# A change to a kernel

A Trainium2 kernel in raw Bass. Each change is traced through the code before it is run; then its result is given, and at the end why.

## The inputs

The reference program's inputs, by name, type and shape:

~~~text
x: float32 [3125, 32]
src: int32 [100000]
dst: int32 [100000]
edge_attr_4: float32 [100000, 4]
L0_gnn_W1: float32 [64, 64]
L0_gnn_b1: float32 [64]
L0_gnn_W2: float32 [64, 128]
L0_gnn_b2: float32 [128]
L0_gnn_W3: float32 [128, 64]
L0_gnn_b3: float32 [64]
L0_gnn_W4: float32 [64, 32]
L0_gnn_b4: float32 [32]
L2_gnn_weight: float32 [32, 32]
L2_gnn_bias: float32 [32]
L3_gnn_Wl1: float32 [32, 256]
L3_gnn_Wr1: float32 [32, 256]
L3_gnn_att1: float32 [8, 32]
L3_gnn_b1: float32 [32]
L3_gnn_g1: float32 [32]
L3_gnn_be1: float32 [32]
L3_gnn_Wl2: float32 [32, 256]
L3_gnn_Wr2: float32 [32, 256]
L3_gnn_att2: float32 [8, 32]
L3_gnn_b2: float32 [32]
L3_gnn_g2: float32 [32]
L3_gnn_be2: float32 [32]
L3_gnn_Wl3: float32 [32, 256]
L3_gnn_Wr3: float32 [32, 256]
L3_gnn_att3: float32 [8, 32]
L3_gnn_b3: float32 [32]
L3_gnn_g3: float32 [32]
L3_gnn_be3: float32 [32]
~~~

## The kernel

This version passes the check below. Parts that the changes do not touch are left out, as marked.

~~~python
from contextlib import ExitStack
import numpy as np
import concourse.bass as bass
from concourse import mybir
ALU = mybir.AluOpType
ACT = mybir.ActivationFunctionType
AX = mybir.AxisListType
F32 = mybir.dt.float32
BF16 = mybir.dt.bfloat16
I32 = mybir.dt.int32
F16 = mybir.dt.float16
P = 128
N = 3125
C = 32
E = 100000
W = -(-N // P)
LAST = N - (W - 1) * P
BLOCK = 256
BLOCKS = -(-E // BLOCK)
STEPS = -(-(BLOCKS + W - 1) // 8) * 8
SLOTS = 2 * STEPS
G = SLOTS // 8
HALF = G // 2
# ... lines 24 to 28 left out
LAYERS = 3
PIECES = 16
PIECE = 4
CHUNK = PIECES * PIECE
CHUNKS = SLOTS // CHUNK
Q = SLOTS // PIECES
LAG = 10
SPAN = 512
HALF_W = 13
FOLD = SPAN // P
GROUPS = -(-W // FOLD)
# ... lines 40 to 45 left out
TAB = C + 3 * C // 2
ZC = HC + H
HK = C + 1
# ... lines 49 to 52 left out
assert G % 4 == 0 and SLOTS % CHUNK == 0 and Q % 4 == 0 and G == 8 * CHUNKS
def build(nc, x, edge_blocks, L0, W_gcn, b_gcn, gat, out):
    with ExitStack() as ctx:
        def sb(name, shape, dt=F32):
            return ctx.enter_context(nc.sbuf_tensor(name, shape, dt))
        def sem(name):
            return ctx.enter_context(nc.semaphore(name))
        ps = ctx.enter_context(nc.psum_tensor("ps", [P, 8, 512], F32))
# ... lines 61 to 63 left out
        r_dram = nc.dram_tensor("r_dram", [STEPS, BLOCK], F16).ap()
# ... lines 65 to 80 left out
        rows = sb("rows", [P, 3, 8, TAB])
# ... lines 82 to 85 left out
        gmask = sb("gmask", [P, 2, 8, GROUPS])
        lanes = sb("lanes", [P, FOLD])
# ... lines 88 to 91 left out
        iota = sb("iota", [P, P])
# ... lines 93 to 102 left out
        wcat = [sb(f"wcat{l}", [P, 2, ZC]) for l in range(LAYERS)]
        wsum = [sb(f"wsum{l}", [P, ZC]) for l in range(LAYERS)]
        wstk = [sb(f"wstk{l}", [P, 2, C]) for l in range(LAYERS)]
        attblk = [sb(f"attblk{l}", [P, 2, 7 * H]) for l in range(LAYERS)]
        linblk = [sb(f"linblk{l}", [P, 7 * H]) for l in range(LAYERS)]
        attrow = [sb(f"attrow{l}", [P, HC]) for l in range(LAYERS)]
        brow = [sb(f"brow{l}", [P, 3, C]) for l in range(LAYERS)]
# ... lines 110 to 112 left out
        chan = [sb(f"chan{l}", [P, 3]) for l in range(LAYERS)]
# ... lines 114 to 117 left out
        state = sb("state", [1, 2, H, PIECES + 1])
        staterow = sb("staterow", [1, 2, P])
        carrycol = sb("carrycol", [P, 2])
        anyF = sb("anyF", [P, CHUNKS])
        anyR = sb("anyR", [P, CHUNKS])
        firsts = sb("firsts", [1, 2, CHUNKS])
# ... lines 124 to 130 stand in the diff
        root = sb("root", [P, 2 * C])
        lastmask = sb("lastmask", [P, 1])
        empty = sb("empty", [P, W])
        block_no = sb("block_no", [P, 4], I32)
        win = sb("win", [P, 16, W + 1])
        win_i = sb("win_i", [P, 2, W + 1], I32)
        powers = [nodecol[:, 2, :], nodecol[:, 4, :], nodecol[:, 2, :], nodecol[:, 7, :], nodecol[:, 2, :]] \
            + [bn[:, 1, 0:1]] * LAYERS + [nodecol[:, 2, :]]
# ... lines 139 to 171 left out
        grp = src
# ... lines 173 to 176 left out
        cand0 = o0[:, 1200:1200 + GROUPS * C].rearrange("p (g c) -> p g c", g=GROUPS)
        bt0 = [o0[:, 1424 + 2048 * k:1424 + 2048 * (k + 1)].bitcast(BF16).rearrange("p (k n e) -> p k n e", k=FOLD, n=8)
# ... lines 179 to 182 left out
        spanhot0 = o2[:, 5760:5760 + G * GROUPS // 2].bitcast(BF16).rearrange("p (s g) -> p s g", s=G)
        rline = [o0[:, 512 * k:512 * (k + 1)].bitcast(F16) for k in range(2)]
        bt = [o0[:, 1024 + 2048 * k:1024 + 2048 * (k + 1)].bitcast(BF16).rearrange("p (k e) -> p k e", k=FOLD)
              for k in range(2)]
        rows4 = [rows[:, 0, :, :], rows[:, 1, :, :]] + [o0[:, 5120 + 640 * k:5120 + 640 * (k + 1)].rearrange(
# ... lines 188 to 190 left out
        picked = [o2[:, 2048 + 1792 * k:2048 + 1792 * (k + 1)].rearrange("p (j g c) -> p j g c", j=8, g=GROUPS)
# ... lines 192 to 199 left out
        cand = o0[:, 2224:2224 + GROUPS * C].rearrange("p (g c) -> p g c", g=GROUPS)
        bt1 = [o0[:, 2560 + 1024 * k:2560 + 1024 * (k + 1)].bitcast(BF16).rearrange("p (k n e) -> p k n e", k=FOLD, n=4)
               for k in range(2)]
        rline1 = [T2[:, :, :].rearrange("p w c -> p (w c)")[:, 64 + 256 * k:320 + 256 * k].bitcast(F16) for k in range(2)]
        hotb = o1[:, 2560:3584].bitcast(BF16).rearrange("p (b j n) -> p b j n", b=2, j=8)
        rowparts = [rows[:, b, :, :].rearrange("p j c -> p (j c)").bitcast(BF16).rearrange("p (j c) -> p j c", j=8)
# ... lines 206 to 210 left out
        xs = o2[:, 2048:2048 + 2 * CHUNK * HK].rearrange("p (a n j c) -> p a n j c", a=2, n=8, j=8)
# ... lines 212 to 217 left out
        XT, Z, LG, PB, AG, MISC = 0, 1, 3, 4, 5, 7
# ... lines 219 to 242 left out
        rows_in3 = [sem(f"rows_in3_{b}") for b in range(3)]
# ... lines 244 to 254 left out
        x_made, xt_ready, xs_kept = sem("x_made"), sem("xt_ready"), sem("xs_kept")
# ... lines 256 to 262 left out
        pm_made, att_summed, att_added = sem("pm_made"), sem("att_summed"), sem("att_added")
# ... lines 264 to 276 left out
        r1_in = [sem(f"r1_in{b}") for b in range(2)]
        bt1_made, one_read, one_picked, one_kept = sem("bt1_made"), sem("one_read"), sem("one_picked"), sem("one_kept")
# ... lines 279 to 291 left out
        zn_summed, zn_read = sem("zn_summed"), sem("zn_read")
# ... lines 293 to 298 left out
        block = ctx.enter_context(nc.Block())
        n_gat = {3 + l: l for l in range(LAYERS)}
        def piece_of(g):
            return 4 * (g % 2) + g % 8 // 2
        def piece_slots(g):
            c, n = g // 8, piece_of(g)
# ... lines 305 to 311 stand in the diff
                if g >= 3:
                    pool.wait_ge(x0_made, g - 2)
                for j in range(7):
                    pool.indirect_dma_start(
                        rows[:, g % 3, j, :], None, table,
                        bass.IndirectOffsetOnAxis(ap=idx[:, 8 * g + j:8 * g + j + 1], axis=0)).then_inc(gathered[g % 3], 16)
        def pool_attention(pool, l):
            pool.wait_ge(table_stored, 16 * (l + 4))
            for g in range(G):
                n = l * G + g
# ... lines 322 to 328 stand in the diff
        def pool_convolution(pool, pas):
            pool.wait_ge(table_stored, 16 * (pas + 1))
            for p_, g in enumerate(PLAIN):
                at = (pas - 1) * NP + p_
                if at >= 4:
                    pool.wait_ge(plain_summed, at - 3)
# ... lines 335 to 339 left out
        def _(pool):
            pool.iota(iota[:, :], [[1, P]], 0, 0, allow_small_or_imprecise_dtypes=True).then_inc(consts_made, 1)
            pool.memset(ones[:, :], 1.0).then_inc(consts_made, 1)
            pool.wait_ge(consts_made, 2)
            pool.affine_select(ident[:, :], ones[:, :], [[-1, P]], ALU.is_equal, 0.0, 0, 1).then_inc(consts_made, 1)
            pool.iota(step4, [[P, 4]], 0, 1, allow_small_or_imprecise_dtypes=True
                      ).then_inc(consts_made, 1)
            pool.iota(lastmask[:, :], [[0, 1]], 0, 1, allow_small_or_imprecise_dtypes=True).then_inc(consts_made, 1)
            pool.iota(lane[:, :], [[0, 1]], 0, 1, allow_small_or_imprecise_dtypes=True).then_inc(consts_made, 1)
# ... lines 349 to 357 left out
            for l in range(LAYERS):
# ... lines 359 to 368 left out
        def sp_pass0(sp):
            sp.wait_ge(table_stored, 16)
            sp.wait_ge(r_stored, 128)
            def numbers_for(g):
                if g >= G:
                    return
                b = g % 2
                if g >= 2:
                    sp.wait_ge(turned_made, g - 1)
                sp.dma_start(dline[b], d_dram[4 * g:4 * g + 4, :].rearrange("a r -> (a r)").partition_broadcast(P)
                             ).then_inc(d_in[b], 16)
            def sources_for(c):
                if c >= CHUNKS:
                    return
                if c >= 2:
                    sp.wait_ge(bt0_made, FOLD * (c - 1))
                first = CHUNK * c + 7
                sp.dma_start(rline0[c % 2].rearrange("p (n e) -> p n e", n=8),
                             r_dram.rearrange("a (f e) -> (a f) e", f=2)[first:first + 57:8, :].partition_broadcast(P)
# ... lines 388 to 400 left out
            for g in range(2):
                numbers_for(g)
# ... lines 403 to 406 left out
            for g in range(G):
                numbers_for(g + 2)
# ... lines 409 to 412 left out
            for b in range(2):
                sp.wait_ge(turned_stored[b], 16 * HALF)
                sp.wait_ge(hot_stored[b], 16 * HALF)
        def sp_attention(sp, l):
# ... lines 417 to 425 left out
                                 turned_dram[8 * c + 4 * half + n // 2, :, at:at + 512]).then_inc(halves_in[b], 16)
            def hot_for(k):
                b, c, n = k % 2, k // 8, piece_of(k)
                if k >= 2:
                    sp.wait_ge(att_summed, 4 * (l * G + k - 1))
                for half in range(2):
# ... lines 432 to 454 stand in the diff
                    hot_for(u + 2 - LAG)
        def sp_convolution(sp, pas):
            sp.wait_ge(table_stored, 16 * (pas + 1))
            for d, g in enumerate(DENSE):
                at = (pas - 1) * ND + d
                b = at % 2
                if at >= 2:
                    sp.wait_ge(bt_made, FOLD * (at - 1))
                sp.dma_start(rline[b], r_dram[4 * g:4 * g + 4, :].rearrange("a r -> (a r)").partition_broadcast(P)
# ... lines 464 to 471 left out
        weights = [
# ... lines 473 to 479 left out
            (b3row[:, :], L0[5].partition_broadcast(P)), (b4row[:, :], L0[7].partition_broadcast(P)),
            (wg[:, :], W_gcn), (bgrow[:, :], b_gcn.partition_broadcast(P)),
        ]
        for l, (Wl, Wr, att, bias, gamma, beta) in enumerate(gat):
# ... lines 484 to 489 left out
            weights += [(attrow[l][:, :], flat.partition_broadcast(P))]
            weights += [(chan[l][q * C:(q + 1) * C, k:k + 1], v.rearrange("(p a) -> p a", a=1))
                        for q in range(4) for k, v in enumerate((bias, gamma, beta))]
            weights += [(brow[l][:, k, :], v.partition_broadcast(P)) for k, v in enumerate((bias, gamma, beta))]
# ... lines 494 to 496 left out
        def _(sp):
# ... lines 498 to 506 left out
            sp.wait_ge(weights_zeroed, 2 + 3 * LAYERS)
# ... lines 508 to 511 left out
            for g in range(4):
                ns = min(P, STEPS - P * g)
                sp.dma_start(r_dram[P * g:P * g + ns, :], r_half[0:ns, g, :]).then_inc(r_stored, 16)
                sp.dma_start(d_dram[P * g:P * g + ns, :], d_half[0:ns, g, :]).then_inc(r_stored, 16)
            sp_pass0(sp)
            store_table(sp, 1)
            sp_convolution(sp, 1)
            store_table(sp, 2)
            sp_convolution(sp, 2)
            for l in range(LAYERS):
                store_table(sp, 3 + l)
                if l == 0:
# ... lines 524 to 530 stand in the diff
            sp.dma_start(out[(W - 1) * P:N, :], X[0:LAST, W - 1, :]).then_inc(out_stored, 16)
            sp.wait_ge(out_stored, 32)
        def act_pass0(act):
            for s in range(G + 1):
                if s > 0:
                    act.wait_ge(h1_summed, s)
                    act.activation(h1, ps[:, 4, :], ACT.Relu, bias=bcol[:, 0:1]).then_inc(h1_made, 1)
                    act.wait_ge(h2_summed, s)
                    act.activation(h2, ps[:, 5:7, :].rearrange("p k c -> p (k c)"), ACT.Relu, bias=bcol[:, 1:2]
                                   ).then_inc(h2_made, 1)
                if s < G:
                    act.wait_ge(x0_made, s + 1)
                    act.activation(xT[:, s % 2, :], ps[:, 0, :], ACT.Copy).then_inc(xT_copied, 1)
# ... lines 544 to 551 stand in the diff
            def leaky(g, t):
                act.wait_ge(z_summed, 4 * (l * G + g) + 2 * t + 2)
                if g >= 2:
                    act.wait_ge(l_summed, 4 * (l * G + 2 * (g // 2)))
                for side in range(2):
                    act.activation(rz[g % 2][:, 2 * t + side, :], ps[:, Z + side, :], ACT.Relu).then_inc(rz_made, 1)
            def weights_of(k):
# ... lines 559 to 562 left out
                act.activation(to[:, :, :, PC:PC + H],
                               endmax.rearrange("p (j a r) -> p a j r", j=4, a=2)[:, :, :, H * n:H * n + H],
                               ACT.Copy).then_inc(pm_made, 1)
            keep(0)
            turn(0)
            for u in range(G + LAG):
                phase, done = u % 8, u // 8 - 1
                if phase == 0 and 0 <= done < CHUNKS:
                    act.wait_ge(l_summed, 4 * (l * G + 8 * done + 8))
                    act.activation(lg, ps[:, LG, :], ACT.Copy).then_inc(lg_copied, 1)
                if phase == 2 and 0 <= done < CHUNKS:
                    act.wait_ge(lasts_turned, l * CHUNKS + done + 1)
                    act.activation(endmax, ps[:, MISC, :], ACT.Copy).then_inc(endmax_copied, 1)
# ... lines 576 to 579 left out
                k = u + 1 - LAG
# ... lines 581 to 584 left out
                if phase == 1 and 0 <= done < CHUNKS:
# ... lines 586 to 592 left out
        def act_degree(act):
            for g in range(G):
# ... lines 595 to 597 left out
                for j in range(8):
                    last_ = act.activation(srchot[:, b, j, 0:P], iota[:, :], ACT.Abs, bias=src_b[:, 8 * g + j:8 * g + j + 1])
# ... lines 600 to 603 left out
        def act_small(act, n, rows_, to):
            act.wait_ge(small_turned, n + 1)
            for k in range(NT):
                c = min(512, W * P - 512 * k)
                act.activation(to[0:rows_, 512 * k:512 * k + c], ps[0:rows_, k, 0:c], ACT.Copy
                               ).then_inc(small_copied, 1)
        def act_table(act, n):
            act.wait_ge(x_given, n)
            act.activation(tab[:, :, 0:C], (T1[:, :, :] if n < 3 else X[:, :, :]), ACT.Copy).then_inc(tab_copied, 1)
# ... lines 613 to 616 left out
        def _(act):
# ... lines 618 to 623 left out
            act.wait_ge(weights_zeroed, 2 + 3 * LAYERS)
# ... lines 625 to 627 left out
            for g in range(4):
                ns = min(P, STEPS - P * g)
                act.wait_ge(slots_turned, 4 + g + 1)
                for r, to in enumerate((prevf, nextf)):
                    for hf in range(2):
                        k = 2 * r + hf
                        act.activation(to.rearrange("p (s f) -> p s f", f=2)[:, P * g:P * g + ns, hf],
                                       ps[:, 2 * g + 1, k * P:k * P + ns], ACT.Copy).then_inc(slots_copied, 1)
            act.wait_ge(lasts_found, 1)
            for q in range(PIECE):
                act.activation(spreads[1].rearrange("p (c q) r h -> p c q r h", c=CHUNKS)[:, :, q, :, :],
                               last.rearrange("p (c r q) -> p c q r", c=CHUNKS, r=PIECES)[:, :, q, :].unsqueeze(3).broadcast_to(
                                   [P, CHUNKS, PIECES, H]), ACT.Copy, scale=-BIG).then_inc(lasts_spread, 1)
            for n in range(2 * Q // 4):
# ... lines 642 to 644 left out
                act.activation(tile[:, 4 * k:4 * k + 4, :].rearrange("p g e -> p (g e)"), ps[:, n % 8, :], ACT.Copy
# ... lines 646 to 659 left out
            for to, of in ((XQ[:, 0:512], ps[:, 2, :]), (XQ[:, 512:768], ps[:, 3, 0:256]), (XQ[0:C, 768:896], ps[0:C, 3, 256:384])):
                act.activation(to, of, ACT.Copy).then_inc(xq_made, 1)
            for l in range(LAYERS):
# ... lines 663 to 667 left out
                for n in range(YT):
                    c = min(4, 2 * W - 4 * n) * P
                    act.wait_ge(y_turned, l * YT + n + 1)
                    act.activation(yT[:, 512 * n:512 * n + c], ps[:, 1 + n % 6, 0:c], ACT.Copy).then_inc(y_copied, 1)
                act.wait_ge(scaled, 2 * l + 1)
                for k, (p_, a, b) in enumerate(((P, 0, 768), (C, 768, 768 + LAST))):
# ... lines 674 to 676 left out
                if l < LAYERS - 1:
# ... lines 678 to 680 left out
            act_root(act, 5 + LAYERS)
        def pe_pass0(pe):
            def read_one(g):
                c, n = g // 8, g % 8
                pe.wait_ge(bt0_made, FOLD * (c + 1))
                if g > 0:
                    pe.wait_ge(one0_picked, g)
                for k in range(FOLD):
                    cols = len(range(k, W, FOLD)) * C
                    for s in range(3):
                        mm = pe.matmul(ps[:, 1, 0:cols], bt0[c % 2][:, k, n, :], tab0[:, k::FOLD, s * C:(s + 1) * C],
                                       start=(k == 0 and s == 0), stop=(k == FOLD - 1 and s == 2), skip_group_check=True)
                mm.then_inc(one0_read, 1)
# ... lines 694 to 737 left out
            read_one(0)
            read_one(1)
            for s in range(G + 2):
                if 0 <= s - 1 < G:
                    first_layer(s - 1)
                if s + 2 < G:
                    read_one(s + 2)
# ... lines 745 to 752 left out
        def pe_convolution(pe, pas):
            base, dbase = (pas - 1) * NP, (pas - 1) * ND
            def read(i):
                d = dbase + i // 4
                b = d % 2
                pe.wait_ge(bt_made, FOLD * (d + 1))
                if 4 * dbase + i > 1:
                    pe.wait_ge(picked_made, 4 * dbase + i - 1)
                for j in range(2):
                    at = (2 * (i % 4) + j) * P
                    for k in range(FOLD):
                        n = len(range(k, W, FOLD)) * C
                        for s in range(3):
                            mm = pe.matmul(ps[:, GB + i % 2, 224 * j:224 * j + n], bt[b][:, k, at:at + P],
                                           tabparts[:, k::FOLD, (2 + s) * C:(3 + s) * C],
                                           start=(k == 0 and s == 0), stop=(k == FOLD - 1 and s == 2),
# ... lines 769 to 806 left out
            for n, (kind, i) in enumerate(ITEMS):
# ... lines 808 to 818 left out
                pe.matmul(ps[:, DEG, 0:W], zeros[:, 0:P], zeros[:, 0:W], start=False, stop=True,
                          skip_group_check=True).then_inc(degree_summed, 1)
        def pe_attention(pe, l):
            def rows_in(g):
                b = g % 2
                pe.wait_ge(xt_ready, l * G + g)
# ... lines 825 to 837 stand in the diff
                            elif s == 0:
                                m3 = pe.matmul(ps[q:q + C, XT, j * P:(j + 1) * P], xs[:, (g // 8) % 2, g % 8, 7, 0:C],
                                               ident[:, :], start=True, stop=True)
                                m3.then_inc(x_made, 1)
                            m2 = pe.matmul(ps[q + C:q + 2 * C, XT, j * P:(j + 1) * P],
# ... lines 843 to 849 stand in the diff
                pe.wait_ge(xt_ready, l * G + g + 1)
                pe.wait_ge(rz_made, 4 * (l * G + g) + 2 * t)
                for side in range(2):
                    q = 64 * side
                    pe.matmul(ps[:, Z + side, :], wcat[l][q:q + 64, side, t * P:(t + 1) * P], xT[q:q + 64, g % 2, :],
                              start=True, stop=True).then_inc(z_summed, 1)
            def linear(pair):
# ... lines 857 to 859 left out
                for g in pair:
                    for side in range(2):
                        q, at = 64 * side, 64 * side + 32 * (g % 2)
                        pe.matmul(ps[at:at + 32, LG, :], linblk[l][q:q + 64, (3 - m) * H:(7 - m) * H],
                                  xT[q:q + 64, g % 2, :], start=(m == 0), stop=False, skip_group_check=True)
            def logits(pair):
                m = pair[0] % 8 // 2
                pe.wait_ge(rz_made, 4 * (l * G + pair[1]) + 4)
                for t in range(2):
                    for g in pair:
                        for side in range(2):
                            at = 64 * side + 32 * (g % 2)
                            pe.matmul(ps[at:at + 32, LG, :], attblk[l][:, t, (3 - m) * H:(7 - m) * H],
# ... lines 873 to 887 stand in the diff
            def self_sums(i):
                if i > 0:
                    pe.wait_ge(zn_read, l * W + 4 * i)
                for q in range(min(4, W - 4 * i)):
                    pe.matmul(ps[:, 4 + q, 0:ZC], XQ[q * C:(q + 1) * C, i * P:(i + 1) * P], wsum[l][q * C:(q + 1) * C, :],
                              start=True, stop=True).then_inc(zn_summed, 1)
            def sums_half(k, side):
                b = k % 2
                if side == 0:
                    pe.wait_ge(hot_in[b], 32 * (l * HALF + k // 2 + 1))
                    pe.wait_ge(pm_made, l * G + k + 1)
                pe.wait_ge(px_made, 2 * (l * G + k) + side + 1)
                for i in range(2):
# ... lines 901 to 908 stand in the diff
                    mm.then_inc(att_summed, 1)
# ... lines 910 to 917 stand in the diff
                ends = 0 <= done < CHUNKS
                if u < G:
                    z_half(u, 0)
                if phase == 1 and ends:
                    pe.wait_ge(carry_made, at + 1)
# ... lines 923 to 933 stand in the diff
                if 0 <= k < G:
                    sums_half(k, 0)
                if phase == 2 and ends and done > 0:
                    pe.wait_ge(fdiag_made, at + 1)
                    pe.wait_ge(endmax_copied, at + 1)
                    pe.matmul(ps[:, MISC, 0:H], ones[0:H, :], fdiag[:, :], start=True, stop=True).then_inc(fall_spread, 1)
# ... lines 940 to 945 left out
                if phase == 0 and ends:
                    pe.wait_ge(heads_made, at + 1)
                    for m, col in enumerate((upto[:, 511:512], anyF[:, done:done + 1], most_[:, 0:1],
# ... lines 949 to 952 left out
                if phase == 1 and ends:
                    pe.wait_ge(weight_made, at + 1)
                    if at > 0:
                        pe.wait_ge(px_made, 2 * (l * G + 8 * done))
                    for m in range(4):
                        mm = pe.transpose(ps[:, PB, m * P:(m + 1) * P], weight[:, m * P:(m + 1) * P], ident[:, :])
# ... lines 959 to 966 stand in the diff
                    for m in range(4):
                        mm = pe.transpose(ps[:, MISC, m * P:(m + 1) * P], lasts[:, m * P:(m + 1) * P], ident[:, :])
                    mm.then_inc(lasts_turned, 1)
        def pe_small(pe, n, src_, cols, weight, at):
            pe.wait_ge(small_asked, n + 1)
            for w in range(W):
                mm = pe.transpose(ps[0:cols, w // 4, (w % 4) * P:(w % 4 + 1) * P], src_[:, w, 0:cols], ident[:, :])
            mm.then_inc(small_turned, 1)
            pe.wait_ge(small_copied, NT * (n + 1))
            if weight is not None:
                for w in range(W):
                    mm = pe.matmul(out_at(w), at[0:cols, w * P:(w + 1) * P], weight, start=True, stop=True)
# ... lines 979 to 1024 left out
        def _(pe):
# ... lines 1026 to 1041 left out
            for n in range(2 * Q // 4):
# ... lines 1043 to 1045 left out
                if n == Q // 4:
                    pe.wait_ge(lasts_spread, PIECE)
# ... lines 1048 to 1066 left out
            for l in range(LAYERS):
                pe_attention(pe, l)
                pe_attention_out(pe, l)
        def wide(ap, cols):
            return ap.unsqueeze(2).broadcast_to([ap.shape[0], ap.shape[1], cols])
        def down(ap, k):
            return ap.unsqueeze(1).broadcast_to([ap.shape[0], k, ap.shape[1]])
        @block.vector
        def _(v):
# ... lines 1076 to 1080 left out
            def tt(o, a, b, op):
                link(v.tensor_tensor(o, a, b, op))
# ... lines 1083 to 1100 left out
            def layernorm(of):
# ... lines 1102 to 1104 left out
                tt(T2[:, :, :], of, wide(mean, C), ALU.subtract)
# ... lines 1106 to 1109 left out
                tt(X[:, :, :], T2[:, :, :], wide(var, C), ALU.mult)
            def give_table(of, first=False):
                hi, mid, lo = (tabparts[:, :, (2 + k) * C:(3 + k) * C] for k in range(3))
                if first:
# ... lines 1114 to 1132 left out
            ts(win[:, 11, 0:W], iota[:, 0:W], -float(P), 0.5, ALU.mult, ALU.add)
# ... lines 1134 to 1161 left out
            tt(cmp4, wide(step4, W), down(ends[:, 0:W], 4), ALU.is_ge)
            link(v.tensor_reduce(win4, cmp4, AX.X, ALU.add))
            tt(cmp4, cmp4, down(incr[:, 0:W], 4), ALU.mult)
# ... lines 1165 to 1178 left out
            for k in range(FOLD):
# ... lines 1180 to 1198 left out
            for r, to in enumerate((src, dstf)):
# ... lines 1200 to 1214 left out
            for q in range(PIECE):
                ts(to[:, :, q, :, :], of[:, :, q, :].unsqueeze(3).broadcast_to([P, CHUNKS, PIECES, H]), -BIG, None, ALU.mult)
            v.sem_inc(flags_spread, 1)
            stt(dloc[:, :].rearrange("p (s f) -> p s f", f=2), wide(step_win[:, 0:STEPS], 2), -float(P),
# ... lines 1219 to 1226 left out
            tt(spanhot0, wide(valid.rearrange("p (g j) -> p g j", j=8)[:, :, 7], GROUPS), down(iota[:, 0:GROUPS], G), ALU.is_equal)
# ... lines 1228 to 1237 left out
            cp(ps[:, 3, 0:P], iota[:, :])
# ... lines 1239 to 1248 left out
            def turned0(g):
# ... lines 1250 to 1254 left out
                v.tensor_scalar(turned[:, b, :], dline[b], lanes[:, 0:1], None, ALU.is_equal).then_inc(turned_made, 1)
            def hot0(g):
# ... lines 1257 to 1262 left out
                v.tensor_tensor(hot[:, b, :, :], wide(dloc[:, 8 * g:8 * g + 8], P), down(ps[:, 3, 0:P], 8),
                                ALU.is_equal).then_inc(hot_made, 1)
            def stationary0(c, k):
# ... lines 1266 to 1269 left out
                v.tensor_scalar(bt0[c % 2][:, k, :, :].rearrange("p n e -> p (n e)"), rline0[c % 2], lanes[:, k:k + 1],
                                None, ALU.is_equal).then_inc(bt0_made, 1)
            def pick0(g):
# ... lines 1273 to 1275 left out
                v.tensor_tensor(cand0, ps[:, 1, 0:GROUPS * C].rearrange("p (g c) -> p g c", g=GROUPS),
                                wide(spanhot0[:, g, :], C), ALU.mult).then_inc(one0_picked, 1)
# ... lines 1278 to 1281 left out
            def bias0(g):
# ... lines 1283 to 1285 left out
                v.tensor_tensor(h3[:, :, 0:HID], ps[:, 7, :].rearrange("p (j c) -> p j c", j=8),
                                down(b3row[:, :], 8), ALU.add).then_inc(h3_biased, 1)
                v.wait_ge(h3_biased, g + 1)
                v.tensor_scalar(h3[:, :, 0:HID], h3[:, :, 0:HID], 0.0, None, ALU.max).then_inc(h3_made, 1)
            def add0(g):
# ... lines 1291 to 1293 left out
                for k, w in enumerate(windows):
# ... lines 1295 to 1298 left out
            def prepare0(n):
# ... lines 1300 to 1306 left out
                if n == 2:
                    stt(src_b, src_a, float(P), src, ALU.mult, ALU.subtract)
                    tt(src_a, src_a, gone, ALU.add)
                if n == 3:
                    cp(slint, src)
                    ts(slint, slint, 9, None, ALU.arith_shift_right)
# ... lines 1313 to 1320 stand in the diff
                    q = n - 18
                    at = slice(q * C, (q + 1) * C)
                    cp(alike[at, :].rearrange("p (k c) -> p k c", k=4), down(ident[at, at], 4))
                if 22 <= n < 22 + LAYERS:
                    at = attblk[n - 22][:, :, 3 * H:4 * H]
                    ts(at, at, 0.8, None, ALU.mult)
            turned0(0)
            for k in range(FOLD):
# ... lines 1329 to 1346 left out
            for b in range(2):
                v.wait_ge(hot_stored[b], 16 * HALF)
# ... lines 1349 to 1354 left out
            ts(empty[:, :], count, 0.0, -BIG, ALU.is_equal, ALU.mult)
            v.wait_ge(small_summed, 1)
            tt(T1[:, :, :], wide(count, C), down(b4row[:, :], W), ALU.mult)
            for w, o in out_parts():
                tt(T1[:, w, :], T1[:, w, :], o, ALU.add)
            tt(T1[:, :, :], T1[:, :, :], wide(inv, C), ALU.mult)
# ... lines 1361 to 1365 left out
            summed = acc[:, :, GROUPS * C:(GROUPS + 1) * C]
            def gcn(pas):
                base, dbase = (pas - 1) * NP, (pas - 1) * ND
                link(v.memset(acc[:, :, 0:3 * C], 0.0))
                cp(ps[:, IOTA, 0:P], iota[:, :])
# ... lines 1371 to 1374 left out
                def add(w, cols, of, made, count):
                    at = acc[:, bass.ds(w, 1), 0:cols].rearrange("p a c -> p (a c)")
# ... lines 1377 to 1379 left out
                def stationary(d, k):
# ... lines 1381 to 1383 left out
                    if k == 0:
# ... lines 1385 to 1389 left out
                        link(v.tensor_tensor(gmask[:, b, :, :], wide(grp[:, 8 * g:8 * g + 8], GROUPS),
                                             down(iota[:, 0:GROUPS], 8), ALU.is_equal))
                    v.tensor_scalar(bt[b][:, k, :], rline[b], lanes[:, k:k + 1], None, ALU.is_equal).then_inc(bt_made, 1)
                def pick(i):
                    d, at = dbase + i // 4, 2 * (i % 4)
                    v.wait_ge(dense_read, 4 * dbase + i + 1)
                    v.tensor_tensor(picked[d % 2][:, at:at + 2, :, :],
                                    ps[:, GB + i % 2, 0:2 * GROUPS * C].rearrange("p (j g c) -> p j g c", j=2, g=GROUPS),
                                    gmask[:, d % 2, at:at + 2, :].unsqueeze(3).broadcast_to([P, 2, GROUPS, C]), ALU.mult
# ... lines 1399 to 1410 left out
                def plain_one_hot(p_):
# ... lines 1412 to 1414 left out
                    v.tensor_tensor(hotb[:, at % 2, :, :], wide(dloc[:, 8 * g:8 * g + 8], P), down(ps[:, IOTA, 0:P], 8),
                                    ALU.is_equal).then_inc(plain_hot, 1)
                def add_plain(p_):
# ... lines 1418 to 1420 left out
                    for k, w in enumerate(ws):
                        add(w, 3 * C, ps[:, at % 2, k * 3 * C:(k + 1) * 3 * C], plain_added, 4 * at + k + 1)
                def degree_groups(g):
                    if g >= 2:
                        v.wait_ge(degree_step, g - 1)
                    v.tensor_tensor(srchot[:, g % 2, :, P:P + W], wide(src_a[:, 8 * g:8 * g + 8], W),
                                    down(ps[:, IOTA, 0:W], 8), ALU.is_equal).then_inc(grp_hot, 1)
# ... lines 1428 to 1430 left out
                for k in range(FOLD):
# ... lines 1432 to 1434 left out
                for n, (kind, i) in enumerate(ITEMS):
# ... lines 1436 to 1449 left out
            tt(T1[:, :, :], X[:, :, :], wide(dis, C), ALU.mult)
# ... lines 1451 to 1454 left out
            for l in range(LAYERS):
                stt(tmp2, wcat[l][:, :, 0:HC], 0.2, down(attrow[l][:, :], 2), ALU.mult, ALU.mult)
# ... lines 1457 to 1466 left out
            tt(T1[:, :, :], summed, wide(dis, C), ALU.mult)
# ... lines 1468 to 1472 left out
            tt(T1[:, :, :], X[:, :, :], wide(out_rs, C), ALU.mult)
# ... lines 1474 to 1482 left out
            ts(first_hot[:, :], ps[:, 2, 0:CHUNKS], lane[:, 0:1], None, ALU.is_equal)
            cp(first_old[:, :], ps[:, 2, CHUNKS:2 * CHUNKS])
            for k, t in enumerate((ahead, behind)):
                link(v.memset(t[:, :, :, :], -BIG))
            gcn(2)
            tt(T1[:, :, :], summed, wide(rs, C), ALU.mult)
            v.sem_inc(small_asked, 1)
            v.wait_ge(small_summed, 2)
            for w, o in out_parts():
# ... lines 1492 to 1512 stand in the diff
            def attention(l):
                def found(k):
                    code = v.value_load(packed2[0:1, k:k + 1], min_val=0, max_val=(1 << 20) - 1)
                    return [window_of(v, code, i) for i in range(4)]
                def weigh(k, side):
                    n = piece_of(k)
# ... lines 1519 to 1526 stand in the diff
                                    xs[:, (k // 8) % 2, k % 8, 4 * side:4 * side + 4, :].unsqueeze(2).broadcast_to([P, 4, H, HK]),
                                    ALU.mult).then_inc(px_made, 1)
                def add(k, side, windows):
                    for i in range(2):
                        m = 4 * (l * G + k) + 2 * side + i
                        at = acc[:, bass.ds(windows[2 * side + i], 1), 0:PC + H].rearrange("p a c -> p (a c)")
                        v.wait_ge(att_summed, m + 1)
                        v.wait_ge(att_added, m)
                        v.tensor_tensor(at, at, ps[:, AG + i, 0:PC + H], ALU.add).then_inc(att_added, 1)
                def scan_ahead(c, first):
                    return v.tensor_tensor_scan(upto, newF[:, 4 * c:4 * c + 4, :].rearrange("p q e -> p (q e)"), lg, first,
                                                ALU.add, ALU.max)
                def scan_back(c, first):
                    return v.tensor_tensor_scan(most_[:, ::-1],
                                                newR[:, 4 * c:4 * c + 4, :].rearrange("p q e -> p (q e)")[:, ::-1],
                                                upto[:, ::-1], first, ALU.add, ALU.max)
# ... lines 1543 to 1573 left out
                for u in range(8, G + LAG):
                    phase, c, k = u % 8, u // 8 - 1, u - LAG
                    ends = 0 <= c < CHUNKS
                    if phase == 1 and ends:
                        settle(c)
                    if phase == 2 and ends and c > 0:
                        v.wait_ge(fall_spread, l * (CHUNKS - 1) + c)
                        ts(fscale[:, :], ps[:, MISC, 0:H], first_hot[:, c:c + 1], 1.0, ALU.mult, ALU.add)
                    windows = found(k) if 0 <= k < G else None
                    if phase == 2 and ends and c > 0:
                        at = acc[:, bass.ds(windows[0], 1), 0:PC].rearrange("p a (h k) -> p (a h) k", k=HK)
# ... lines 1585 to 1595 stand in the diff
                        v.wait_ge(lg_copied, l * CHUNKS + c + 1)
                        link(scan_ahead(c, -BIG))
                        scan_back(c, -BIG).then_inc(heads_made, 1)
                        if windows:
                            add(k, 0, windows)
                        pick()
                        if 0 <= k + 1 < G:
# ... lines 1603 to 1606 left out
                    elif phase == 1 and ends:
# ... lines 1608 to 1625 left out
                        if windows:
                            add(k, 1, windows)
            sizes = ((P, 0, 512), (P, 512, 768), (C, 768, 768 + LAST))
            selfsum = T2f[:, 0:4 * H].rearrange("p (w h) -> p w h", w=4)
            for l in range(LAYERS):
                give_table(X[:, :, :])
# ... lines 1632 to 1642 stand in the diff
                        stt(prodself[:, q, :], ps[:, 4 + q, 0:HC], 0.0, attrow[l][:, :], ALU.max, ALU.mult)
                        link(v.tensor_copy(lself[:, 4 * i + q, :], ps[:, 4 + q, HC:ZC]))
                        v.sem_inc(zn_read, 1)
                    if n > 0:
# ... lines 1647 to 1654 stand in the diff
                v.wait_ge(att_added, 4 * G * (l + 1))
                a, s0, s1, m = (selfcol[:, k, :, :] for k in (2, 0, 1, 3))
                tt(a, acc[:, :, PC:PC + H], wide(empty[:, :], H), ALU.add)
                tt(m, a, lself[:, :, :], ALU.max)
                tt(s0, a, m, ALU.subtract)
                tt(s1, lself[:, :, :], m, ALU.subtract)
# ... lines 1661 to 1683 left out
                for k, (p_, a, b) in enumerate(sizes):
# ... lines 1685 to 1688 left out
                    if l < LAYERS - 1:
# ... lines 1690 to 1712 left out
                for k, w in enumerate((slice(0, 16), slice(16, W))):
                    n = w.stop - w.start
                    v.wait_ge(norm_turned, 2 * l + k + 1)
                    tt(X[:, w, :], ps[:, 3 + k, 0:n * C].rearrange("p (w c) -> p w c", c=C), down(brow[l][:, 2, :], n), ALU.add)
# ... lines 1717 to 1720 left out
def kernel(**inputs):
# ... lines 1722 to 1727 left out
    def given(name, a):
        a = _np.ascontiguousarray(a)
        arrays[f"in_{name}"] = a
        return nc.dram_tensor(f"in_{name}", a.shape, _mybir.dt.from_np(a.dtype), kind="ExternalInput").ap()
# ... lines 1732 to 1734 left out
    rows = [_np.concatenate([src, _np.zeros(pad, src.dtype)]), _np.concatenate([dst, none[1:]]),
            _np.concatenate([none[:1], dst, none[1:]])[:-1], _np.concatenate([dst[1:], none])]
    blocks = _np.stack([r.reshape(BLOCKS, BLOCK) for r in rows], axis=1).reshape(BLOCKS, ROWS * BLOCK)
# ... lines 1738 to 1741 left out
    gat = [[given(f"{k}{l}", inputs[f"L3_gnn_{k}{l}"]) for k in ("Wl", "Wr", "att", "b", "g", "be")]
           for l in range(1, LAYERS + 1)]
# ... lines 1744 to 1747 left out
~~~

## The check

Each version is built for the chip and then run in the instruction-level simulator with its race detector on. The run must end, and the outputs must be finite and agree with the reference within bounds. A version can fail by a data race, a semaphore race, a deadlock, NaN or inf, wrong values, a read of memory that it has not written, or a refusal by the build. The simulator fills memory that was never written with NaN and refuses most reads of bytes that still belong to an earlier tile.

## Change 1, to the kernel above

~~~diff
--- before.py
+++ after.py
@@ -124,7 +124,7 @@
         first_hot = sb("first_hot", [P, CHUNKS])
         first_old = sb("first_old", [P, CHUNKS])
         lane = sb("lane", [P, 1])
-        spanhot = sb("spanhot", [P, HALF, GROUPS], BF16)
+        spanhot = sb("spanhot", [P, G, GROUPS], BF16)
         fall = sb("fall", [H, 1])
         fdiag = sb("fdiag", [H, H])
         fscale = sb("fscale", [P, H])
@@ -305,7 +305,7 @@
             return [CHUNK * c + PIECE * n + j for j in range(4)] + [CHUNK * c + CHUNK // 2 + PIECE * n + j for j in range(4)]
         def rows_there(l, g):
             n = l * G + g
-            return rows_in3[n % 2], 16 * sum(8 - k % 2 for k in range(n % 2, n + 1, 2))
+            return rows_in3[n % 2], 16 * 7 * (n // 2 + 1)
         def pool_edges(pool):
             pool.wait_ge(table_stored, 16)
             for g in range(G):
@@ -322,7 +322,7 @@
                 if n >= 2:
                     pool.wait_ge(x_made, 4 * (n - 1))
                     pool.wait_ge(xs_kept, n - 1)
-                for j, s in enumerate(piece_slots(g)[0:8 - g % 2]):
+                for j, s in enumerate(piece_slots(g)[0:7]):
                     pool.indirect_dma_start(
                         rows[:, n % 2, j, :], None, table,
                         bass.IndirectOffsetOnAxis(ap=idx[:, s:s + 1], axis=0)).then_inc(rows_in3[n % 2], 16)
@@ -432,23 +432,25 @@
                     at = 512 * (n % 2)
                     sp.dma_start(hot[:, b, 4 * half:4 * half + 4, :].rearrange("p j n -> p (j n)"),
                                  hot_dram[8 * c + 4 * half + n // 2, :, at:at + 512]).then_inc(hot_in[b], 16)
-            def numbers_for(c):
-                if c >= CHUNKS:
+            def numbers_for(hc):
+                if hc >= 2 * CHUNKS:
                     return
-                at = l * CHUNKS + c
+                at = l * 2 * CHUNKS + hc
                 if at >= 2:
                     sp.wait_ge(bt1_made, FOLD * (at - 1))
-                first = CHUNK * c + CHUNK // 2 + 4 * PIECE + PIECE - 1
-                sp.dma_start(rline1[at % 2].rearrange("p (n e) -> p n e", n=4),
-                             r_dram.rearrange("a (f e) -> (a f) e", f=2)[first:first + 13:4, :].partition_broadcast(P)
-                             ).then_inc(r1_in[at % 2], 16)
+                last_of = r_dram.rearrange("a (f e) -> (a f) e", f=2).rearrange("(c t b m q) e -> c t b m q e", t=2, b=2, m=4, q=PIECE)
+                for b in range(2):
+                    sp.dma_start(rline1[at % 2].rearrange("p (b m e) -> p b m e", b=2, m=2)[:, b, :, :],
+                                 last_of[hc // 2, 1, b, 2 * (hc % 2):2 * (hc % 2) + 2, PIECE - 1, :].partition_broadcast(P)
+                                 ).then_inc(r1_in[at % 2], 16)
             numbers_for(0)
             rows_for(0)
             rows_for(1)
             numbers_for(1)
+            numbers_for(2)
             for u in range(G + LAG):
-                if u % 8 == 5:
-                    numbers_for(u // 8 + 2)
+                if u % 4 == 2:
+                    numbers_for((u + 10) // 4)
                 if u + 2 < G:
                     rows_for(u + 2)
                 if 0 <= u + 2 - LAG < G:
@@ -524,7 +526,7 @@
                     sp.dma_start(x0_dram, X[:, :, :].rearrange("p w c -> p (w c)")).then_inc(x0_stored, 16)
                 sp_attention(sp, l)
             sp.wait_ge(x0_stored, 16)
-            sp.wait_ge(bt1_made, FOLD * CHUNKS * LAYERS)
+            sp.wait_ge(bt1_made, FOLD * 2 * CHUNKS * LAYERS)
             sp.dma_start(T2[:, :, :].rearrange("p w c -> p (w c)"), x0_dram).then_inc(x0_in, 16)
             sp.wait_ge(table_ready, 4 + LAYERS)
             sp.dma_start(out[0:(W - 1) * P, :].rearrange("(w p) c -> p w c", p=P), X[:, 0:W - 1, :]).then_inc(out_stored, 16)
@@ -544,8 +546,7 @@
         def act_attention(act, l):
             def keep(g):
                 act.wait_ge(*rows_there(l, g))
-                n = 8 - g % 2
-                act.activation(xs[:, (g // 8) % 2, g % 8, 0:n, 0:C], rows[:, (l * G + g) % 2, 0:n, 0:C], ACT.Copy).then_inc(xs_kept, 1)
+                act.activation(xs[:, (g // 8) % 2, g % 8, 0:7, 0:C], rows[:, (l * G + g) % 2, 0:7, 0:C], ACT.Copy).then_inc(xs_kept, 1)
             def turn(g):
                 act.wait_ge(x_made, 4 * (l * G + g + 1))
                 act.activation(xT[:, g % 2, :], ps[:, XT, :], ACT.Copy).then_inc(xt_ready, 1)
@@ -825,13 +826,12 @@
                 pe.wait_ge(halves_in[b], 32 * (l * HALF + g // 2 + 1))
                 pe.wait_ge(xwin_in[b], 64 * ((l + 1) * HALF + g // 2 + 1))
                 pe.wait_ge(*rows_there(l, g))
-                if g % 2 == 1:
-                    pe.wait_ge(one_kept, (l * G + g) // 2 + 1)
+                pe.wait_ge(one_kept, l * G + g + 1)
                 for j in range(4):
                     for s in range(3):
                         for side in range(2):
                             q, at = 64 * side, 4 * side + j
-                            if at < 7 or g % 2 == 0:
+                            if at < 7:
                                 m1 = pe.matmul(ps[q:q + C, XT, j * P:(j + 1) * P],
                                                rowparts[(l * G + g) % 2][:, at, 2 * C + s * C:2 * C + (s + 1) * C], identb[:, :],
                                                start=(s == 0), stop=(s == 2))
@@ -843,7 +843,7 @@
                                            xwin[:, b, 2 * side + j // 2, s * C:(s + 1) * C],
                                            turned[:, b, at * P:(at + 1) * P], start=(s == 0), stop=(s == 2))
                             if j == 3 and s == 2:
-                                if side == 0 or g % 2 == 0:
+                                if side == 0:
                                     m1.then_inc(x_made, 1)
                                 m2.then_inc(x_made, 1)
             def z_half(g, t):
@@ -873,15 +873,14 @@
                                       rz[g % 2][:, 2 * t + side, :], start=False, stop=(m == 3 and t == 1),
                                       skip_group_check=True).then_inc(l_summed, 1)
             def read_one(g):
-                c, m = g // 8, g % 8 // 2
-                at = l * CHUNKS + c
+                at = l * 2 * CHUNKS + g // 4
                 pe.wait_ge(bt1_made, FOLD * (at + 1))
                 if l * G + g > 1:
-                    pe.wait_ge(one_picked, (l * G + g) // 2)
+                    pe.wait_ge(one_picked, l * G + g - 1)
                 for k in range(FOLD):
                     cols = len(range(k, W, FOLD)) * C
                     for s in range(3):
-                        mm = pe.matmul(ps[:, AG, 272:272 + cols], bt1[at % 2][:, k, m, :],
+                        mm = pe.matmul(ps[:, AG + g % 2, 272:272 + cols], bt1[at % 2][:, k, 2 * (g % 2) + g % 4 // 2, :],
                                        tabC[:, k::FOLD, s * C:(s + 1) * C], start=(k == 0 and s == 0),
                                        stop=(k == FOLD - 1 and s == 2), skip_group_check=True)
                 mm.then_inc(one_read, 1)
@@ -901,8 +900,6 @@
                     of_bank = 4 * (l * G + k) + 2 * side + i - 1
                     if of_bank > 0:
                         pe.wait_ge(att_added, of_bank)
-                    if side == 1 and i == 0:
-                        pe.wait_ge(one_picked, (l * G + min(k + LAG + 4, G)) // 2)
                     for j in range(2):
                         mm = pe.matmul(ps[:, AG + i, 0:PC + H], hot[:, b, 4 * side + 2 * i + j, :],
                                        px[b][:, 4 * side + 2 * i + j, :], start=(j == 0), stop=(j == 1))
@@ -910,8 +907,10 @@
             pe.wait_ge(table_ready, 4 + l)
             pe.wait_ge(xq_made, 3 + 2 * l)
             pe.wait_ge(tab_kept, l + 1)
+            read_one(0)
+            read_one(1)
             rows_in(0)
-            read_one(1)
+            read_one(2)
             for u in range(G + LAG):
                 phase, done, k = u % 8, u // 8 - 1, u - LAG
                 at = l * CHUNKS + done
@@ -923,11 +922,8 @@
                     for m in range(2):
                         pe.transpose(ps[:, MISC, m:m + 1], staterow[0:1, m, :], ident[0:1, 0:1]).then_inc(cols_turned, 1)
                 if u < QUADS:
-                    pe.wait_ge(one_picked, (l * G + u + 3) // 2)
                     self_sums(u)
-                if u >= 8 and u % 2 == 0 and u + 3 < G:
-                    if k > 0:
-                        pe.wait_ge(att_added, 4 * (l * G + k) - 1)
+                if u >= 8 and u + 3 < G:
                     read_one(u + 3)
                 if u == 8:
                     pe.wait_ge(zn_read, (l + 1) * W)
@@ -959,8 +955,7 @@
                     mm.then_inc(weight_turned, 1)
                 if u < G and u % 2 == 1:
                     logits((u - 1, u))
-                if u < 8 and u % 2 == 0:
-                    pe.wait_ge(zn_read, l * W + min(4 * u + 2, W))
+                if u < 8:
                     read_one(u + 3)
                 if phase == 1 and ends:
                     pe.wait_ge(lasts_made, at + 1)
@@ -1313,8 +1308,10 @@
                     cp(grp, slint)
                 if 4 <= n < 4 + CHUNKS:
                     c = n - 4
-                    ones_of = grp.rearrange("p (c a b m j) -> p c a b m j", c=CHUNKS, a=2, b=2, m=4)[:, :, 1, 1, :, PIECE - 1]
-                    tt(spanhot[:, 4 * c:4 * c + 4, :], wide(ones_of[:, c, :], GROUPS), down(iota[:, 0:GROUPS], 4), ALU.is_equal)
+                    ones_of = grp.rearrange("p (c a b m j) -> p c a b m j", c=CHUNKS, a=2, b=2, m=4)[:, c, 1, :, :, PIECE - 1]
+                    for b in range(2):
+                        tt(spanhot[:, 8 * c + b:8 * c + 8:2, :], wide(ones_of[:, b, :], GROUPS), down(iota[:, 0:GROUPS], 4),
+                           ALU.is_equal)
                 if n == 17:
                     ts(lastmask[:, :], lastmask[:, :], float(LAST), None, ALU.is_lt)
                 if 18 <= n < 22:
@@ -1492,21 +1489,23 @@
                 tt(T2[:, w, :], o, down(bgrow[:, :], w.stop - w.start), ALU.add)
             stt(T1[:, :, :], T2[:, :, :], 0.0, X[:, :, :], ALU.max, ALU.add)
             layernorm(T1[:, :, :])
-            def stationary_one(l, c, k):
-                at = l * CHUNKS + c
+            def stationary_one(l, hc, k):
+                if hc >= 2 * CHUNKS:
+                    return
+                at = l * 2 * CHUNKS + hc
                 if k == 0:
-                    v.wait_ge(r1_in[at % 2], 16 * (at // 2 + 1))
+                    v.wait_ge(r1_in[at % 2], 32 * (at // 2 + 1))
                     if at >= 2:
                         v.wait_ge(one_read, 4 * (at - 1))
                 v.tensor_scalar(bt1[at % 2][:, k, :, :].rearrange("p n e -> p (n e)"), rline1[at % 2], lanes[:, k:k + 1],
                                 None, ALU.is_equal).then_inc(bt1_made, 1)
             def pick_one(l, g):
-                at = (l * G + g) // 2
+                at = l * G + g
                 v.wait_ge(one_read, at + 1)
                 if at > 0:
                     v.wait_ge(one_kept, at)
-                v.tensor_tensor(cand, ps[:, AG, 272:272 + GROUPS * C].rearrange("p (g c) -> p g c", g=GROUPS),
-                                wide(spanhot[:, g // 2, :], C), ALU.mult).then_inc(one_picked, 1)
+                v.tensor_tensor(cand, ps[:, AG + g % 2, 272:272 + GROUPS * C].rearrange("p (g c) -> p g c", g=GROUPS),
+                                wide(spanhot[:, g, :], C), ALU.mult).then_inc(one_picked, 1)
                 v.wait_ge(one_picked, at + 1)
                 v.tensor_reduce(xs[:, (g // 8) % 2, g % 8, 7, 0:C], cand.rearrange("p g c -> p c g"), AX.X, ALU.add
                                 ).then_inc(one_kept, 1)
@@ -1519,8 +1518,7 @@
                     if k % 8 == 0:
                         v.wait_ge(weight_turned, l * CHUNKS + k // 8 + 1)
                     v.wait_ge(xs_kept, l * G + k + 1)
-                    if k % 2 == 1:
-                        v.wait_ge(one_kept, (l * G + k) // 2 + 1)
+                    v.wait_ge(one_kept, l * G + k + 1)
                     to = px[k % 2][:, 4 * side:4 * side + 4, 0:PC].rearrange("p j (h k) -> p j h k", k=HK)
                     at = ps[:, PB, :].rearrange("p (j a r) -> p a j r", j=4, a=2)[:, side, :, H * n:H * n + H]
                     v.tensor_tensor(to, at.unsqueeze(3).broadcast_to([P, 4, H, HK]),
@@ -1585,11 +1583,9 @@
                         v.wait_ge(att_added, 4 * (l * G + k))
                         link(v.tensor_tensor(at, at, fscale[:, :].unsqueeze(2).broadcast_to([P, H, HK]), ALU.mult))
                     def pick():
-                        if u % 2 == 0 and u + 3 < G:
+                        if u + 3 < G:
                             pick_one(l, u + 3)
-                    if phase in (3, 4) and u // 8 + 1 < CHUNKS:
-                        for q in range(2):
-                            stationary_one(l, u // 8 + 1, 2 * (phase - 3) + q)
+                    stationary_one(l, (u + 7) // 4, (u + 3) % 4)
                     if phase == 0 and ends:
                         if k + 1 >= 0 and k + 1 < G:
                             weigh(k + 1, 0)
@@ -1632,11 +1628,12 @@
                 v.tensor_copy(tabC, tabparts[:, :, 2 * C:5 * C]).then_inc(tab_kept, 1)
                 for k in range(FOLD):
                     stationary_one(l, 0, k)
-                pick_one(l, 1)
+                for g in range(3):
+                    pick_one(l, g)
+                for k in range(FOLD - 1):
+                    stationary_one(l, 1, k)
                 for i in range(8):
-                    if i in (3, 4):
-                        for k in range(2):
-                            stationary_one(l, 1, 2 * (i - 3) + k)
+                    stationary_one(l, (i + 7) // 4, (i + 3) % 4)
                     n = min(4, W - 4 * i)
                     for q in range(n):
                         v.wait_ge(zn_summed, l * W + 4 * i + q + 1)
@@ -1647,8 +1644,7 @@
                         link(v.tensor_reduce(selfsum[:, 0:n, :].rearrange("p w h -> p (w h)"),
                                              prodself[:, 0:n, :].rearrange("p w (h c) -> p (w h) c", h=H), AX.X, ALU.add))
                         tt(lself[:, 4 * i:4 * i + n, :], lself[:, 4 * i:4 * i + n, :], selfsum[:, 0:n, :], ALU.add)
-                    if i % 2 == 0:
-                        pick_one(l, i + 3)
+                    pick_one(l, i + 3)
                 link(v.memset(acc[:, :, :], 0.0))
                 link(v.memset(xs[:, :, :, :, C:HK], 1.0))
                 attention(l)
~~~

### Trace

1. The diff in order.
- `spanhot` grows from HALF to G entries.
- `rows_there` and the pool gather take 7 rows for every g. Semaphore `rows_in3`.
- `numbers_for` works on half chunks hc, with two DMAs into `rline1`. Semaphores `r1_in`, `bt1_made`.
- The final `bt1_made` total doubles.
- `keep` copies 7 rows into `xs`.
- `rows_in` always waits `one_kept`, and slot 7 always comes from `xs`. `x_made` is touched.
- `read_one` runs for every g, into bank `AG + g % 2`, columns 272 and up.
- `sums_half` loses its `one_picked` wait.
- The prologue and loop calls of `read_one` change. The waits on `one_picked` before `self_sums`, and on `att_added` and `zn_read` before `read_one`, go.
- `spanhot` is filled for both b.
- `stationary_one`, `pick_one` and `weigh` are re-indexed, and the calls of the first two in the vector loops change.

2. Constants: W=25, BLOCKS=391, STEPS=416, SLOTS=832, G=104, CHUNKS=13, GROUPS=7, FOLD=4. There are 26 half chunks per layer. `spanhot` goes from 728 to 1456 bytes per partition, a small growth.

3. Is the row source right? `(c t b m q)` is 13·2·2·4·4 = 832 rows. For g, `piece_slots` gives slot 7 = 64c+32+4n+3 with n=4(g%2)+g%8//2, so b=g%2 and m=g%8//2. `last_of[hc // 2, 1, b, 2*(hc%2)+..., 3]` gives the same slot. `read_one` takes index `2 * (g % 2) + g % 4 // 2`. For g=5: hc=1, index 2, which is b=1, m=2+0=2, and g%8//2=2. Correct. `spanhot[:, 8c+b:8c+8:2]` puts m at g=8c+b+2m. Correct.

4. Do the DMA counts match? Each hc adds 32, and the wait is `32 * (at // 2 + 1)`. The layer base 26l is even. A buffer's next pair waits for the `bt1_made` of its last user, which itself waited for the full count. Closed. SP issues hc=0,1,2 first, then hc=3 at u=2 and so on up to hc=25 at u=90. The total is FOLD·26·3, as the final wait says.

5. `x_made`: side 0 gives m1 and m2, side 1 gives m3 (at=7) and m2, so four per g. ACT waits `4 * (l * G + g + 1)`. Rows: 7·16 per gather, and the wait is `16 * 7 * (n // 2 + 1)`. Both agree.

6. Deadlock at the start? PE: read 0, read 1, rows_in(0) (needs `one_kept` 1), read 2 (needs `one_picked` 1). DVE picks 0, 1, 2, then builds hc=1, k=0..2. At i=0 it builds k=3 of hc=1. At i=1, hc=2, k=0 waits `one_read` 4. That is read_one(3) at the end of PE u=0, which needs `one_picked` 2. Satisfied. At i=5, hc=3 waits `one_read` 8, given by read_one(7) at u=4. At i=7 and u=7 the pair is pick 10 and read 10.

7. Middle trip u=9: DVE builds hc=4, k=0, needing `one_read` 12. That is read_one(11), issued at PE u=8. PE read_one(12) needs `bt1_made` 16, complete at DVE u=8 (hc=3, k=3). Last: hc=25 is built at u=93..96, read_one(100) is at u=97, and later calls return. No cycle appears in the printed lines.

8. Now PSUM banks. The Trainium skill's PSUM page says two engines on one bank × quadrant at once collide even at disjoint columns, and that guards go by bank. `read_one` writes bank 4 or 5, columns 272 to 495. The attention sums write banks 4 and 5, columns 0 up to PC+H. Are all these kept apart from DVE's reads of the same banks?

9. `sums_half(k, 0)` against pick(u+2): it waits `att_added` of 4k-1, so add(k-1, side 1, i=0) is done. On the vector queue that add is after pick(u+2) in the printed order. Against pick(u+3): DVE does add(k, 0) first, whose waits on `att_summed` cover both banks. Closed.

10. `sums_half(k, 1)`, i=0, writes bank 4. Its waits are `px_made` 2(lG+k)+2 and `att_added` 4(lG+k)+1. The latter is met once add(k, 0, i=0) is done. DVE then does add(k, 0, i=1) and `pick()`, reading bank `AG + (u+3) % 2`. For u=19, k=9, layer 0: pick(22) reads bank 4 after add 37, while the sum waits only for `att_added` 37. Does `px_made` 20 put it after pick(22)? The line after `pick()` tests k+1, and phase 0 weighs side 0 of k+1, so px of k=9 belongs to the trip before; the lines issuing side 1 are left out. The removed wait demanded the pick of the last read issued, and no printed wait replaces it. rows_in(u+1) asks only `one_kept` u+2=21, one short of pick 21 and two short of pick 22. With u even, i=1 meets the pick in bank 5 likewise.

11. `read_one(u+3)` at u≥8 waits only `one_picked` u+2, i.e. pick(u+1), and `bt1_made`. At u=19 it writes bank 4 after pick(20), from DVE trip 18. DVE may still be in add(8, 0) or add(8, 1) of trips 18 and 19−, reading bank 4. In trip 18, pick(21) comes before add(8, 1, i=0), which reads bank 4. The preceding PE sum for k=8 is finished, so nothing on PE waits for that add before the read starts. The removed `att_added` wait of 4k−1 ran only at even u; at k=9 it would ask for 35, exactly this order.

12. In the first trips: `self_sums(i)` at u=1 writes banks 4 to 7 and waits `zn_read` 4. DVE signals the fourth `zn_read` in trip i=0 and only afterwards runs pick_one(3), which reads bank 5. read_one(3) is already issued. PE then may write ps[:, 5] for q=1 during that read. rows_in(1) asks `one_kept` 2 only, and even a rows_in(2) would ask 3, where pick 3 is the fourth. Nothing printed orders them. Also read_one(3) at the end of u=0 writes bank 5 while DVE reads `ps[:, 4 + q, 0:HC]` with q=1. The deleted `zn_read` wait of 2 stood there.

13. Weighing: data indices, counts and slot reuse hold, and no wait cycle shows. Bytes do not overlap in steps 10 to 12, so values would stay right in a byte-exact model. PE writes and DVE reads of banks 4 and 5 are nevertheless unordered, from layer 0's first trips on, because four waits went while reads began to alternate over both banks. The forecast is a PSUM bank conflict reported as a data race. The remaining doubt is left-out lines.

Verdict before the run: it fails with a data race (chance of passing: 17 in 100).

### Result

The version failed with a data race.

~~~text
PsumBankConflict: PSUM bank conflict (core 0): PE WRITE(ps) and the earlier DVE READ(ps) both use PSUM bank 6, partitions 0-31, and nothing orders them: the earlier instruction is DVE instruction #3624 and engine PE is only synchronized with DVE instructions through #3623.
Prior Instruction I-128139 : DVE TensorTensor wait:S[one_kept]>=1 out=[dt.float32@region0_set+2224:[[6656, 128], [1, 224]]] in=[dt.float32@ps_set+3344:[[4096, 128], [1, 224]], dt.bfloat16@spanhot_set+7:[[728, 128], [1, 7], [0, 32]]] op=AluOpType.mult  update:S[one_picked]++1
Current Instruction I-73704 :  PE Matmult out=[dt.float32@ps_set+3072:[[4096, 128], [1, 264]]] in=[dt.float32@wsum0_set+16896:[[264, 32], [1, 264]], dt.float32@XQ_set+57344:[[896, 32], [1, 128]]] start_tensor_calc=True stop_tensor_calc=True tile_size=(32, 128) tile_position=(64, 0)  update:S[zn_summed]++1
~~~

## Trying a fix

Step 12 suspects `self_sums`, but at u=1. Offset 3072 on the PE side is bank 6, and `wsum0` +16896 and `XQ` +57344 are partition 64: i=0, q=2. The DVE side, 3344 with `spanhot` +7, is pick 1 at column 272. So AG is 5, and the alternating banks are 5 and 6, not 4 and 5. PE passes `read_one(2)` on one pick, then `self_sums(0)` writes bank 6 with no wait; the deleted `one_picked` wait set this off. A repair must cover every issued read: u+3 picks. The same slip stands at both places of `read_one`, which need `zn_read` up to q=1 or q=2 and all adds of k-1, and in `sums_half`: side 1 needs pick u+3. Side 0 needs pick u+2, since k=0 has no earlier add to imply it.

~~~diff
--- before.py
+++ after.py
@@ -901,4 +901,6 @@
                     if of_bank > 0:
                         pe.wait_ge(att_added, of_bank)
+                    if i == 0:
+                        pe.wait_ge(one_picked, l * G + min(k + LAG + 3 + side, G))
                     for j in range(2):
                         mm = pe.matmul(ps[:, AG + i, 0:PC + H], hot[:, b, 4 * side + 2 * i + j, :],
@@ -923,6 +925,9 @@
                         pe.transpose(ps[:, MISC, m:m + 1], staterow[0:1, m, :], ident[0:1, 0:1]).then_inc(cols_turned, 1)
                 if u < QUADS:
+                    pe.wait_ge(one_picked, l * G + u + 3)
                     self_sums(u)
                 if u >= 8 and u + 3 < G:
+                    if k > 0:
+                        pe.wait_ge(att_added, 4 * (l * G + k))
                     read_one(u + 3)
                 if u == 8:
@@ -957,4 +962,5 @@
                     logits((u - 1, u))
                 if u < 8:
+                    pe.wait_ge(zn_read, l * W + min(4 * u + 2 + (u + 1) % 2, W))
                     read_one(u + 3)
                 if phase == 1 and ends:
~~~

Each PE write to banks 5 and 6 now follows the last DVE read there: picks before self and attention sums, self reads and adds before the next `read_one`. The awaited picks need only reads already issued, and pick u+3 follows add(k, 0), so no cycle shows. The main risk is the left-out vector branches: if phase 1 or another odd phase calls no `pick()`, or calls it after the side 1 add, the counts deadlock. That is judged less likely than not. Chance of passing: 73 in 100.

The patched version passed the check.

The pass confirms that the added waits order the conflicts the checker follows without a deadlock, so every awaited pick comes; it was not run on a chip. It cures the fault and keeps both banks. The forecast guessed at left-out vector branches. "all adds of k-1" is more than `read_one` needs: even g needs 4k−1 within the layer, and the next sum's i=1 waits 4k anyway. The `sums_half` and `read_one` hunks were not tested alone.

## Why change 1 failed

The deciding rule, in the message and in the Trainium skill's PSUM page, is that a TensorE write and a VectorE read of one bank and quadrant must be ordered even at disjoint columns (0 to 263 against 272 to 495). The page reports an error and mostly wrong reads when they coincide on the chip, so a run on a chip could give wrong values or end with that error; the version was not run there. Before the change `read_one` ran only for odd pieces, into bank 5, and `self_sums` waited on `one_picked` for the picks of the reads already issued. That wait brought back unchanged would ask for one pick at u=0, which is now pick 0 and not pick 1.

The trace in hindsight. The forecast was right. Step 12 found the kind of pair, a pick against `self_sums`, but the reported one is a trip earlier.

False: step 8, "`read_one` writes bank 4 or 5", and the same for the attention sums: the banks are 5 and 6. Steps 10 to 13 carry that error: picks 22 and 20 use bank 5, picks 21 and 3 bank 6, and step 12's "q=1" is q=2 in both of its pairs. The deleted `zn_read` wait of 2 would cover only q=0 and q=1, so bringing it back unchanged would not do for `read_one(3)`. Step 11, "after pick(20), from DVE trip 18": pick 20 is in trip 17. Step 11, "DVE may still be in add(8, 0)": the side 1 sums of k=8, earlier on the PE queue, waited for `att_added` 33 and 34, so only the adds of side 1 can still be open, and they belong to trip 18. Step 9's argument on pick(u+2) does not reach k=0, which has no earlier add in its layer to imply pick u+2; whether `px_made` implies it there depends on left-out lines, and the patch's side 0 wait covers it.

Step 10 leaned on left-out lines for `weigh`. Its pair and those of steps 11 and 12 are not named by the message. The patched version puts a wait at each of these places, but no run shows which of them the check would have refused. It only adds waits and ran to the end, which bears out the finding of steps 6 and 7 that there is no cycle.

To carry over. When a change spreads a PSUM result over two banks and deletes waits, compute each bank number from its printed constant, then check that every other writer of those banks, first trip included, is ordered after the last read issued before it, by its own wait or by one earlier on its queue.
